# A change to a kernel

A Trainium2 kernel in raw Bass. Each change is traced through the code before it is run; then its result is given, and at the end why.

## The inputs

From the reference program:

~~~python
kernel_name = 'mk_conv_seq_d2_conv_nchw1024_d26d3c'
~~~

The reference program's inputs, by name, type and shape:

~~~text
x: float32 [2, 1024, 64, 64]
L0_conv_w1: float32 [256, 1024, 1, 1]
L0_conv_g1: float32 [256]
L0_conv_b1: float32 [256]
L0_conv_m1: float32 [256]
L0_conv_v1: float32 [256]
L0_conv_w_off: float32 [18, 256, 3, 3]
L0_conv_b_off: float32 [18]
L0_conv_w2: float32 [256, 256, 3, 3]
L0_conv_g2: float32 [256]
L0_conv_b2: float32 [256]
L0_conv_m2: float32 [256]
L0_conv_v2: float32 [256]
L0_conv_w3: float32 [1024, 256, 1, 1]
L0_conv_g3: float32 [1024]
L0_conv_b3: float32 [1024]
L0_conv_m3: float32 [1024]
L0_conv_v3: float32 [1024]
L1_conv_Wt: float32 [512, 1024]
L1_conv_Wp: float32 [512, 1024]
L1_conv_Wg: float32 [512, 1024]
L1_conv_Wz: float32 [1024, 512]
L1_conv_gn_w: float32 [1024]
L1_conv_gn_b: float32 [1024]
~~~

## The kernel

This version passes the check below. Parts that the changes do not touch are left out, as marked.

~~~python
import concourse.bass as bass
from concourse import mybir
import math
fp32 = mybir.dt.float32
f32r = mybir.dt.float32r
i32 = mybir.dt.int32
ALU = mybir.AluOpType
ACT = mybir.ActivationFunctionType
AX = mybir.AxisListType
IMGS, CIN, CMID, SIDE, CP = 2, 1024, 256, 64, 512
PIX = SIDE * SIDE
NPX = 512
CHUNKS = PIX // NPX
ALLC = IMGS * CHUNKS
ROWS = NPX // SIDE
TILES = NPX // 128
KIN, KMID, KCP = CIN // 128, CMID // 128, CP // 128
TAPS = 9
NOFF = 2 * TAPS
# ... lines 20 to 22 left out
VC = TAPS * CMID
VGROUPS = [(j * 512, min(VC, j * 512 + 512)) for j in range(5)]
HALF = PIX // 256
WIDE = (TAPS, 7)
GAMMA = 0.0001
ALPHA2 = [(math.sqrt((2.0 * GAMMA) ** o / math.factorial(o) * math.exp(-2.0 * GAMMA))) ** 2 for o in range(3)]
PAIRS = IMGS * PIX // 256
UNITS = PAIRS * TAPS
PADS = sum((7 if w else 0) + (3 if w < TAPS else 0) for w in WIDE)
GD = 3
GROUPS = 3 * KCP
# ... lines 34 to 37 left out
def tap(u):
    return ORDER[u % TAPS]
def gathers(u):
    return 1 if tap(u) < WIDE[u // TAPS // (PAIRS // IMGS)] else 2
# ... lines 42 to 48 left out
def gather_count(u, i):
    return sum(gathers(v) for v in range(u + 1) if slot_of(v, i) == slot_of(u, i))
ALONE = 4
def shared(p):
    return p >= ALONE
def prod_count(u):
    return u + 1 - ALONE * TAPS
def corner(u, c):
    return 2 + (c if gathers(u) == 1 else (0, 2, 1, 3)[c])
def f_points():
# ... lines 59 to 65 stand in the diff
def p_points(start):
    ends, n = [], start
# ... lines 68 to 74 stand in the diff
P_ENDS = p_points(F_ENDS[-1])
ENDS = F_ENDS + P_ENDS
def sums_due(k):
    return [p for p in range(PAIRS) for e in [next(i for i, n in enumerate(ENDS) if n >= TAPS * p + TAPS)] if e + (2 if e < len(F_ENDS) - 2 else 1) == k]
TAB_OPS = 22
def adds_by(x):
    return max(0, min(64, 3 * (x - 3) // 2, x + 4))
def at_least(eng, sem, value):
    if value > 0:
        eng.wait_ge(sem, value)
def product(nc, out, wh, wl, xh, xl, first, last):
    nc.tensor.matmul(out, wh, xh, start=first, stop=False)
# ... lines 87 to 91 left out
        self.at = 8320
    def put(self, name, shape, dt=fp32, at=None):
        size = 4
        for n in shape[1:]:
            size *= n
        if at is None:
            at = self.at
            self.at += (size + 31) // 32 * 32
        return self.nc.alloc_sbuf_tensor_at(name, shape, dt, offset=at)
    def region(self, size):
        at = self.at
        self.at += size
        return at
def program(nc, d):
    m = Memory(nc)
    KB = 1024
    G_AT = m.region(24 * KB)
    G = [[m.put(f"g{i}_{j}", [128, 4, CMID], at=G_AT + 4 * KB * (2 * j + i)) for j in range(GD)] for i in range(2)]
    A_AT = m.region(8 * KB)
    A = m.put("a", [128, 4, CMID], at=A_AT)
    G[0].append(m.put("g0_3", [128, 4, CMID], at=A_AT + 4 * KB))
    AO_AT = m.region(2 * KB)
    AO = m.put("ao", [128, 2, CMID], at=AO_AT)
    TBL = [m.put(f"tbl{i}", [128, 2, TAPS, 6]) for i in range(3)]
# ... lines 116 to 127 left out
    R1 = m.region(16 * KB)
    W1H, W1L = (m.put(n, [128, KIN * CMID], f32r, at=R1 + i * 8 * KB) for i, n in enumerate(("w1h", "w1l")))
    R2 = m.region(36 * KB)
    XIN = [m.put(f"xin{i}", [128, 2, NPX], at=R2 + 4 * KB * i) for i in range(XR)]
    XH = [m.put(f"xh{i}", [128, 2, NPX], f32r, at=R2 + 4 * KB * (XR + i)) for i in range(XR)]
    XL = [m.put(f"xl{i}", [128, 2, NPX], f32r, at=R2 + 4 * KB * (2 * XR + i)) for i in range(XR)]
    R3 = m.region(54 * KB)
    W2H, W2L = (m.put(n, [128, KMID, VC], f32r, at=R3 + i * 18 * KB) for i, n in enumerate(("w2h", "w2l")))
    VB = [m.put(f"vb{i}", [128, TAPS, CMID], at=R3 + 36 * KB + 9 * KB * i) for i in range(2)]
    R5 = m.region(30 * KB)
    O1H = [m.put(f"o1h{i}", [128, KMID, ROWS + 2, SIDE], f32r, at=R5 + 5 * KB * i) for i in range(3)]
    O1L = [m.put(f"o1l{i}", [128, KMID, ROWS + 2, SIDE], f32r, at=R5 + 5 * KB * (3 + i)) for i in range(3)]
# ... lines 140 to 144 left out
    BASE = m.put("base", [128, 2 * HALF, NOFF])
    BOFF = m.put("boff", [128, HALF, NOFF])
    BASEI = m.put("basei", [128, IMGS, HALF, TAPS])
    OFFS = m.put("offs", [128, HALF, NOFF])
    POS, FLF, GTT = (m.put(n, [128, HALF, NOFF]) for n in ("pos", "flf", "gtt"))
    FLI = m.put("fli", [128, HALF, NOFF], i32)
    TAB = m.put("tab", [128, HALF, TAPS, 6])
    W1R = m.put("w1r", [128, KIN * CMID], at=G_AT)
    W2R = m.put("w2r", [128, KMID, VC], at=G_AT + 8 * KB)
    W3H, W3L = (m.put(n, [128, KMID, CIN], f32r, at=R1 + i * 8 * KB) for i, n in enumerate(("w3h", "w3l")))
    XF = m.put("xf", [128, KIN, NPX], at=R2)
    wl_at = [R2 + 16 * KB, R2 + 24 * KB] + [R3 + 8 * KB * i for i in range(6)] + [R5 + 40 * KB, R5 + 48 * KB, None, R5 + 60 * KB + 128]
    WLH = [m.put(f"wlh{i}", [128, KIN, 128], f32r, at=R2 + 32 * KB if at is None else at) for i, at in enumerate(wl_at)]
    WLL = [m.put(f"wll{i}", [128, KIN, 128], f32r, at=R5 + 56 * KB if at is None else at + 4 * KB) for i, at in enumerate(wl_at)]
    TS = m.put("ts", [128, NPX], at=R3 + 48 * KB)
    GS = m.put("gs", [128, NPX], at=R3 + 50 * KB)
    ACL = m.put("acl", [128, 2, CMID], at=R3 + 52 * KB)
    X1H, X1L = (m.put(n, [128, KIN, NPX], f32r, at=R5 + 16 * KB * i) for i, n in enumerate(("x1h", "x1l")))
    O2H, O2L = (m.put(n, [128, KMID, NPX], f32r, at=R5 + 32 * KB + 4 * KB * i) for i, n in enumerate(("o2h", "o2l")))
    STAGE_AT = [R5 + 68 * KB + 128, R5 + 60 * KB + 128, R5 + 64 * KB + 128]
    STAGE = [m.put(f"stage{i}", [128, 1024], at=at) for i, at in enumerate(STAGE_AT)]
# ... lines 166 to 171 stand in the diff
    YH, YL = (m.put(n, [128, KCP, NPX], f32r, at=R2 + 8 * KB * i) for i, n in enumerate(("yh", "yl")))
    UB = [m.put(f"ub{i}", [128, NPX], at=R5 + 32 * KB + 2 * KB * i) for i in range(2)]
    z_at = [at + 2 * KB * i for g in range(GROUPS) for at in (wl_at[g] or R2 + 32 * KB, wl_at[g] + 4 * KB if wl_at[g] else R5 + 56 * KB) for i in range(2)]
    z_at += [R5 + 2 * KB * i for i in range(16)] + [R5 + 36 * KB, R5 + 38 * KB, R3 + 48 * KB, R3 + 50 * KB, R3 + 52 * KB, AO_AT, STAGE_AT[0]]
    Z = [m.put(f"z{i}", [128, NPX], at=at) for i, at in enumerate(z_at)]
    ZST = m.put("zst", [128, CHUNKS * KIN, 6], at=STAGE_AT[0] + 2 * KB)
    XT = XB + [m.put(f"xt{i}", [128, 2, NPX], at=at + 4 * KB * (i % 4)) for i, at in enumerate([R1] * 4 + [G_AT] * 4 + [R2] * 4)]
    BANK = [nc.alloc_psum_tensor(f"bank{i}", [128, NPX], fp32) for i in range(8)]
    ACC = BANK[0:2]
    RING = [BANK[i] for i in (2, 3, 4, 7)]
# ... lines 182 to 191 left out
    def sem(name):
        used.append(nc.alloc_semaphore(name))
        return used[-1]
    def sems(name, n):
        return [sem(f"{name}{i}") for i in range(n)]
    w1_in, w2_in = sems("w1_in", 4), sems("w2_in", len(VGROUPS))
    wo_in, bn_in, tabc_in, cst_in = (sem(n) for n in ("wo_in", "bn_in", "tabc_in", "cst_in"))
    eps_set, std_done, bn_chain = sem("eps_set"), sem("std_done"), sem("bn_chain")
    bi_step = sem("bi_step")
    pad_set, zero_set, pad_out = sem("pad_set"), sem("zero_set"), sem("pad_out")
    w1h_done, w1l_done, woh_done, wol_done, w2h_done, w2l_done = (sem(n) for n in ("w1h_done", "w1l_done", "woh_done", "wol_done", "w2h_done", "w2l_done"))
    x_in, xh_done, xl_done, x_used = sems("x_in", XR), sem("xh_done"), sem("xl_done"), sem("x_used")
# ... lines 204 to 214 stand in the diff
    gs_done, pg_done, ppg_done, ts_done, t_out = sem("gs_done"), sem("pg_done"), sem("ppg_done"), sem("ts_done"), sem("t_out")
    sums_set, tot_done, totp_done, coef_done = sem("sums_set"), sem("tot_done"), sem("totp_done"), sem("coef_done")
    t_in, u_done, u2_done, yh_done, yl_done = sem("t_in"), sem("u_done"), sem("u2_done"), sem("yh_done"), sem("yl_done")
    z_done, z_ev, y_used, stat_done, ag_done = sem("z_done"), sem("z_ev"), sem("y_used"), sem("stat_done"), sem("ag_done")
    dev_done = sem("dev_done")
    mu_done, var_done, fin_chain, fstd_done, fin_ready = sem("mu_done"), sem("var_done"), sem("fin_chain"), sem("fstd_done"), sem("fin_ready")
    xb_in, sum_done, o_done, out_done = sems("xb_in", len(XT)), sem("sum_done"), sem("o_done"), sems("out_done", 8)
    x_v = d["x"].rearrange("i (k p) n -> i p k n", p=128)
    out_v = d["out"].rearrange("i (k p) n -> i p k n", p=128)
    def stores(img):
        return 2 if WIDE[img] in (0, TAPS) and WIDE[img] else 3 if WIDE[img] else 1
    def vb_count(tiles, b):
        return 16 * sum(stores(i // (CHUNKS * TILES)) for i in range(b, tiles, 2))
# ... lines 228 to 233 left out
    def stage_slot(w):
        return w % 3 if w < 2 + GROUPS - 1 else 0
# ... lines 236 to 243 left out
    def weight_view(w, w3, wl, wz):
        if w < 2:
            return w3[:, w, :]
        if w < 2 + GROUPS:
            return wl[w - 2][:].rearrange("p k c -> p (k c)")
        at = 2 * (w - 2 - GROUPS)
# ... lines 250 to 254 left out
    with nc.Block() as block:
        @block.sync
        def _(sp):
            def load_x(i):
                s, q = divmod(i, 4)
                at_least(sp, xl_done, i - XR + 1)
                sp.dma_start(XIN[i % XR][:], x_v[s // CHUNKS][:, 2 * q:2 * q + 2, s % CHUNKS * NPX:(s % CHUNKS + 1) * NPX]).then_inc(x_in[i % XR], 16)
            def store_v(s, t):
                tile = TILES * s + t
# ... lines 264 to 266 left out
                sp.wait_ge(v_ev, 5 * (tile + 1))
                if w:
                    wide = d["vwide"][img]
                    for dy in range(2):
                        row = HEAD - SIDE * dy
                        dst = wide[row:row + w * PIX].rearrange("(t r) c -> r t c", r=PIX)[px:px + 128, :, CMID * dy:CMID * dy + CMID]
                        sp.dma_start(dst, VB[b][:, 0:w, :]).then_inc(vb_out[b], 16)
                if w < TAPS:
                    dst = d["vone"][img][HEAD:HEAD + (TAPS - w) * PIX].rearrange("(t r) c -> r t c", r=PIX)[px:px + 128]
                    sp.dma_start(dst, VB[b][:, w:TAPS, :]).then_inc(vb_out[b], 16)
            def stage(w):
                if stage_user(w) is not None:
                    sp.wait_ge(wl_done, stage_user(w) + 1)
                src = d["w3"][:, w * CIN:(w + 1) * CIN] if w < 2 else d["wl1"][:, (w - 2) * 1024:(w - 1) * 1024] if w < 2 + GROUPS else \
                    d["wz"][:, (w - 2 - GROUPS) * 1024:(w - 1 - GROUPS) * 1024]
                sp.dma_start(STAGE[stage_slot(w)][:], src).then_inc(st_in[stage_slot(w)], 16)
            for q in range(4):
                cols = slice(512 * q, 512 * q + 512)
                sp.dma_start(W1R[:, cols], d["w1"][:, cols]).then_inc(w1_in[q], 16)
                if q < XR:
                    load_x(q)
            for dst, src in ((BN1, "bn1"), (BN2, "bn2"), (BN3, "bn3")):
                sp.dma_start(dst[:], d[src]).then_inc(bn_in, 16)
            for i in range(XR, 2 * XR):
                load_x(i)
            for j, (lo, hi) in enumerate(VGROUPS):
                if j == 2:
                    load_x(2 * XR)
                sp.dma_start(W2R[:, :, lo:hi], d["w2"][:, :, lo:hi]).then_inc(w2_in[j], 16)
            for dst, src in ((WO, "woff"), (SEL, "sel")):
                sp.dma_start(dst[:], d[src]).then_inc(wo_in, 16)
            for dst, src in ((BASE, "base"), (BOFF, "boff"), (BASEI, "basei")):
                sp.dma_start(dst[:], d[src]).then_inc(tabc_in, 16)
            for dst, src in ((IDENT, "ident"), (ONES, "ones"), (GN, "gn")):
                sp.dma_start(dst[:], d[src]).then_inc(cst_in, 16)
            def table(i):
                img, h = divmod(i, 2)
                sp.wait_ge(tab_done, i + 1)
                sp.dma_start(d["tbl"][img][:, HALF * h:HALF * h + HALF], TAB[:]).then_inc(tab_out, 16)
            def load_xf(n, h):
                if n == 0:
                    sp.wait_ge(x_used, 4 * ALLC)
                else:
                    sp.wait_ge(x1l_done, KIN * (n - 1) + 4 * h + 4)
                    sp.wait_ge(x1_out[h], 16 * n)
                src = x_v[n // CHUNKS][:, 4 * h:4 * h + 4, n % CHUNKS * NPX:(n % CHUNKS + 1) * NPX]
                sp.dma_start(XF[:, 4 * h:4 * h + 4, :], src).then_inc(xf_in[h], 16)
            for s in range(ALLC + 1):
# ... lines 315 to 319 left out
                if s == ALLC - 1:
                    for p in range(2):
                        sp.wait_ge(ao_out, 16 * (p + 1))
                        sp.dma_start(ACL0[:, 2 * p:2 * p + 2, :], d["acc"][p]).then_inc(acl0_in[p], 16)
                    for w in range(2):
                        stage(w)
# ... lines 326 to 328 left out
                if s:
                    for t in range(TILES):
                        store_v(s - 1, t)
                        if t == 0 and 4 * s + 2 * XR + 3 < 4 * ALLC:
                            load_x(4 * s + 2 * XR + 3)
                        if s == ALLC and t == 0:
                            sp.wait_ge(tr_done, TILES)
                            stage(2)
                        if s == ALLC and t:
                            stage(2 + t)
                        if s == ALLC and t == 3:
                            stage(6)
# ... lines 341 to 368 stand in the diff
                at_least(sp, sum_done, 2 * x1_before(j))
                sp.dma_start(XT[slot][:], d["x1"][j // 4][:, 2 * (j % 4):2 * (j % 4) + 2, :]).then_inc(xb_in[slot], 16)
            def store_out(i):
                n, k = i // KIN % CHUNKS, i % KIN
                sp.wait_ge(o_done, i + 1)
                at_least(sp, out_done[i % 8], 16 * (i // 8))
                sp.dma_start(out_v[i // (KIN * CHUNKS)][:, k, n * NPX:(n + 1) * NPX], Z[i % ZRING][:]).then_inc(out_done[i % 8], 16)
            for h in range(2):
                sp.wait_ge(x1_out[h], 16 * ALLC)
            for j in range(len(XB)):
# ... lines 379 to 383 left out
            sp.wait_ge(z_done, IMGS * ZT)
# ... lines 385 to 391 left out
            for b in range(8):
                sp.wait_ge(out_done[b], 16 * IMGS * ZT // 8)
        @block.gpsimd
        def _(pool):
            nc.gpsimd.memset(AO[:], 0.0).then_inc(pad_set, 1)
            def pads():
                pool.wait_ge(pad_set, 1)
                for img in range(IMGS):
                    w = WIDE[img]
                    if w:
                        t, end = d["vwide"][img], w * PIX + HEAD
                        for dst in (t[0:HEAD, 0:CMID], t[0:HEAD - SIDE, CMID:2 * CMID], t[end:end + 96, 0:CMID], t[end + 96:end + FOOT, 0:CMID],
                                    t[end - SIDE:end, CMID:2 * CMID], t[end:end + 96, CMID:2 * CMID], t[end + 96:end + FOOT, CMID:2 * CMID]):
                            pool.dma_start(dst, AO[0:dst.shape[0], 0, :]).then_inc(pad_out, 16)
                    if w < TAPS:
                        t, end = d["vone"][img], (TAPS - w) * PIX + HEAD
                        for dst in (t[0:HEAD], t[end:end + 96], t[end + 96:end + FOOT]):
# ... lines 409 to 415 stand in the diff
            pads()
            for u in range(UNITS):
                p, t = divmod(u, TAPS)
                img = p // (PAIRS // IMGS)
                if u == 0:
                    for b in range(2):
                        pool.wait_ge(vb_out[b], vb_count(TILES * CHUNKS, b))
                    pool.wait_ge(pad_out, 16 * PADS)
                    load_tbl(0)
                    load_tbl(1)
                if p == PAIRS // IMGS and t == 0:
                    for b in range(2):
                        pool.wait_ge(vb_out[b], vb_count(TILES * ALLC, b))
                if t == 0:
                    pool.wait_ge(tbl_in[p % 3], 16 * (p // 3 + 1))
                for i in (1, 0):
                    g, slot = g_in[i][slot_of(u, i)], G[i][slot_of(u, i)]
                    if u == WIDER_FROM + GD:
                        pool.wait_ge(wl_done, 2 + GROUPS)
# ... lines 435 to 447 left out
            pool.wait_ge(g_used[0], UNITS)
# ... lines 449 to 452 left out
        @block.scalar
        def _(act):
            def gather(u):
                p, t = divmod(u, TAPS)
                if t == 0:
                    act.wait_ge(tbl_in[p % 3], 16 * (p // 3 + 1))
                slot = G[1][slot_of(u, 1)]
                act.wait_ge(g_in[1][slot_of(u, 1)], 16 * gather_count(u, 1))
                for c in range(4):
# ... lines 462 to 467 stand in the diff
                    act.dma_start(d["acc"][p], AO[:]).then_inc(ao_out, 16)
            def split_high(w):
                act.wait_ge(st_in[stage_slot(w)], 16 * stage_count(w))
                if w == 0:
                    act.wait_ge(x_used, 4 * ALLC)
                if w == 4:
                    act.wait_ge(v_done, 5 * TILES * ALLC)
                if w == 8:
                    for b in range(2):
# ... lines 477 to 483 stand in the diff
                    act.wait_ge(w3_done, KIN * ALLC)
                nc.scalar.activation(weight_high(w), STAGE[stage_slot(w)][:], ACT.Copy).then_inc(wh_done, 1)
            def x_high(i):
                act.wait_ge(x_in[i % XR], 16 * (i // XR + 1))
                at_least(act, x_used, i - XR + 1)
                nc.scalar.activation(XH[i % XR][:], XIN[i % XR][:], ACT.Copy).then_inc(xh_done, 1)
            def o1(s):
                r, rp = s % 3, (s - 1) % 3
                act.wait_ge(x_used, 4 * s + 4)
# ... lines 493 to 505 left out
            def v_evict(s, t):
                tile = TILES * s + t
# ... lines 508 to 511 left out
            def o2(n):
                if n == 0:
                    act.wait_ge(yp_done, ALLC - 2)
                if n == 1:
                    act.wait_ge(op_done, ALLC)
                act.wait_ge(tr_done, TILES * (n + 1))
# ... lines 518 to 546 left out
            for s in range(ALLC + 2):
                for i in range(4 * s + XR, 4 * s + XR + 3):
                    if i < 4 * ALLC:
                        x_high(i)
                if s == 0:
                    act.wait_ge(bn_chain, 9)
                if s == ALLC:
                    for w in range(2):
                        split_high(w)
                if s < ALLC:
# ... lines 557 to 562 stand in the diff
                    o2(0)
                if s == 0:
                    w2_high(0)
                    w2_high(1)
                if 4 * s + XR + 3 < 4 * ALLC:
                    x_high(4 * s + XR + 3)
                if s == 0:
                    for j in range(2, len(VGROUPS)):
                        w2_high(j)
                    act.wait_ge(wo_in, 32)
                    act.wait_ge(zero_set, 1)
# ... lines 574 to 582 stand in the diff
                    nc.scalar.activation(Y[1][:], YP[0:OFFM, :].rearrange("p (r c) -> p r c", c=SIDE), ACT.Copy).then_inc(y_done, 1)
# ... lines 584 to 595 stand in the diff
                    x1_pair(0, 2 * (s - ALLC) + 1)
# ... lines 597 to 602 stand in the diff
                elif n:
                    act.wait_ge(mm_done, GROUPS * n)
                elif k == 0:
                    act.wait_ge(w3_done, KIN)
                    act.wait_ge(yp_done, ALLC)
                    act.wait_ge(v_done, 5 * TILES * ALLC)
                act.wait_ge(x1_done, KIN * n + k + 1)
                nc.scalar.activation(X1H[:, k, :], XF[:, k, :], ACT.Copy).then_inc(x1h_done, 1)
            def g_evict(j):
                act.wait_ge(mm_done, 3 * j + 1)
                at_least(act, ppg_done, j)
                if j == 0:
                    for b in range(2):
                        act.wait_ge(vb_out[b], vb_count(TILES * ALLC, b))
# ... lines 617 to 625 left out
            def p_gather(c, q, first):
                i = GROUPS * c + q
                at = P_ENDS[i - 1] if i else F_ENDS[-1]
                for u in range(at, min(at + 1, P_ENDS[i])) if first else range(at + 1, P_ENDS[i]):
                    if shared(u // TAPS):
                        gather(u)
# ... lines 632 to 639 left out
                if zc == 0 and k == 0:
                    for h in range(2):
                        act.wait_ge(x1_out[h], 16 * ALLC)
                    act.wait_ge(x1l_done, KIN * ALLC)
                if zc and k < KCP - 1:
                    act.wait_ge(y_used, (KCP - 1) * (zc - 1) + k + 1)
                elif zc:
                    act.wait_ge(z_done, KIN * zc)
                nc.scalar.activation(YH[:, k, :], TB[:, k, :], ACT.Identity, bias=COEF[zc // CHUNKS][:, 0:1]).then_inc(yh_done, 1)
            for k in range(KIN):
# ... lines 650 to 656 stand in the diff
                for q in range(10):
                    if n < ALLC and q == 4:
                        o2(n)
                    p_gather(c, q, True)
                    if q % 3 == 0 and KCP * c + q // 3:
# ... lines 662 to 670 stand in the diff
                    p_gather(c, q, False)
                    if q % 3 == 0 and KCP * c + q // 3:
                        store_t(KCP * c + q // 3 - 1)
                    if n < ALLC and q == 8:
                        store_x1(n, 0)
                    if n == ALLC and q == 4:
                        for k in range(KCP):
                            y_scale(0, k)
                        for k in range(KCP):
                            y_high(0, k)
                    if n == ALLC and q in (3, 5, 6, 7):
                        split_high(2 + GROUPS + (3, 5, 6, 7).index(q))
# ... lines 683 to 686 left out
                for q in (10, 11):
# ... lines 688 to 690 left out
                    store_sums(len(F_ENDS) + GROUPS * c + q)
# ... lines 692 to 724 left out
        def _(v):
            def add_products(u, t, p, h):
                slot = G[1][slot_of(u, 1)][:].rearrange("p a c -> p (a c)")
                acc = A[:, 2:4, :].rearrange("p a c -> p (a c)")
                steps = (TAPS - 1) * (p - ALONE) + t
# ... lines 730 to 733 left out
                if t == 0:
                    at_least(v, fold_done, p)
                    nc.vector.tensor_tensor(acc, slot[:, 0:2 * CMID], slot[:, 2 * CMID:4 * CMID], ALU.add).then_inc(g_used[1], 1)
                elif h == 0:
                    v.wait_ge(g_used[1], u)
                    nc.vector.tensor_tensor(acc, acc, slot[:, 0:2 * CMID], ALU.add).then_inc(half_done, 1)
                else:
                    v.wait_ge(half_done, steps)
                    nc.vector.tensor_tensor(acc, acc, slot[:, 2 * CMID:4 * CMID], ALU.add).then_inc(g_used[1], 1)
            def corner_sum(u, i, c, t, p):
                slot, w = G[i][slot_of(u, i)], corner(u, c)
                acc, scale = A[:, 2 * i + c % 2, :], TBL[p % 3][:, i, tap(u), w:w + 1]
                if c == 0:
                    v.wait_ge(g_in[i][slot_of(u, i)], 16 * gather_count(u, i))
                if t == 0 and c < 2:
                    at_least(v, fold_done, p)
                    nc.vector.tensor_scalar(acc, slot[:, c, :], scale, None, ALU.mult).then_inc(a_done[i], 1)
# ... lines 751 to 755 left out
                ins = nc.vector.scalar_tensor_tensor(out=acc, in0=slot[:, c, :], scalar=scale, in1=acc, op0=ALU.mult, op1=ALU.add)
# ... lines 757 to 760 left out
            def gather(u):
                p, t = divmod(u, TAPS)
                if t == 0:
                    v.wait_ge(tbl_in[p % 3], 16 * (p // 3 + 1))
                if shared(p):
                    for c in range(3):
                        corner_sum(u, 0, c, t, p)
                    add_products(u, t, p, 0)
                    corner_sum(u, 0, 3, t, p)
                    add_products(u, t, p, 1)
                else:
                    for c in range(4):
                        for i in range(2):
                            corner_sum(u, i, c, t, p)
                if t == TAPS - 1:
                    fold(p, u)
            def fold(p, u):
                if p == 0:
                    v.wait_ge(pad_out, 16 * PADS)
                at_least(v, ao_out, 16 * p)
# ... lines 781 to 784 left out
                if not shared(p):
                    v.wait_ge(a_done[1], 3 * u + 3)
                nc.vector.tensor_tensor(AO[:, 1, :], A[:, 2, :], A[:, 3, :], ALU.add).then_inc(fold_done, 1)
            def f_gather(s, point):
                i = 7 * s + point
                for u in range(F_ENDS[i - 1] if i else 0, F_ENDS[i]):
                    gather(u)
            def p_gather(c, q, first):
                i = GROUPS * c + q
                at = P_ENDS[i - 1] if i else F_ENDS[-1]
                for u in range(at, min(at + 1, P_ENDS[i])) if first else range(at + 1, P_ENDS[i]):
                    gather(u)
            def split_low(w):
                v.wait_ge(wh_done, w + 1)
                nc.vector.tensor_tensor(weight_low(w), STAGE[stage_slot(w)][:], weight_high(w).bitcast(fp32), ALU.subtract).then_inc(wl_done, 1)
# ... lines 800 to 819 left out
            def tables(i):
                img, h = divmod(i, 2)
                count = TAB_OPS * i
                def link(ins):
                    nonlocal count
                    count += 1
                    ins.then_inc(tab_chain, 1)
                    v.wait_ge(tab_chain, count)
                if i == 0:
                    v.wait_ge(tabc_in, 48)
                at_least(v, tab_out, 16 * i)
                v.wait_ge(off_done, 4 * i + 4)
                link(nc.vector.tensor_tensor(POS[:], OFFS[:], BOFF[:], ALU.add))
                link(nc.vector.tensor_tensor(POS[:], BASE[:, HALF * h:HALF * h + HALF, :], POS[:], ALU.add))
                link(nc.vector.tensor_scalar(POS[:], POS[:], -1.0, float(SIDE), ALU.max, ALU.min))
                link(nc.vector.tensor_copy(FLI[:], POS[:]))
                link(nc.vector.tensor_copy(FLF[:], FLI[:]))
                link(nc.vector.tensor_tensor(GTT[:], FLF[:], POS[:], ALU.subtract))
                link(nc.vector.tensor_scalar(GTT[:], GTT[:], 0.0, None, ALU.is_gt))
                link(nc.vector.tensor_tensor(FLF[:], FLF[:], GTT[:], ALU.subtract))
                link(nc.vector.tensor_tensor(POS[:], POS[:], FLF[:], ALU.subtract))
                link(nc.vector.tensor_scalar(GTT[:], POS[:], -1.0, 1.0, ALU.mult, ALU.add))
                link(nc.vector.scalar_tensor_tensor(out=GTT[:], in0=FLF[:], scalar=0.0, in1=GTT[:], op0=ALU.is_ge, op1=ALU.mult))
                link(nc.vector.scalar_tensor_tensor(out=GTT[:], in0=FLF[:], scalar=SIDE - 1.0, in1=GTT[:], op0=ALU.is_le, op1=ALU.mult))
                link(nc.vector.scalar_tensor_tensor(out=POS[:], in0=FLF[:], scalar=SIDE - 2.0, in1=POS[:], op0=ALU.is_le, op1=ALU.mult))
                fy, fx = (FLF[:].rearrange("p t (k c) -> p t k c", c=2)[:, :, :, c] for c in range(2))
                hi, lo = (a[:].rearrange("p t (k c) -> p t k c", c=2) for a in (POS, GTT))
                for c, (a, b) in enumerate(((lo, lo), (hi, lo), (lo, hi), (hi, hi))):
                    link(nc.vector.tensor_tensor(TAB[:, :, :, 2 + c], a[:, :, :, 0], b[:, :, :, 1], ALU.mult))
                ix = GTT[:].rearrange("p t o -> p (t o)")[:, 0:HALF * TAPS].rearrange("p (t k) -> p t k", k=TAPS)
                ints = TAB[:].bitcast(i32)
                link(nc.vector.tensor_scalar(ix, fy, float(SIDE), None, ALU.mult))
                link(nc.vector.tensor_tensor(ix, ix, fx, ALU.add))
                link(nc.vector.tensor_tensor(ix, ix, BASEI[:, img], ALU.add))
                link(nc.vector.tensor_copy(ints[:, :, :, 0], ix))
                link(nc.vector.tensor_scalar(ix, ix, float(SIDE), None, ALU.add))
                nc.vector.tensor_copy(ints[:, :, :, 1], ix).then_inc(tab_done, 1)
# ... lines 857 to 895 left out
            for s in range(ALLC + 2):
# ... lines 897 to 899 left out
                if s == ALLC:
                    for w in range(2):
                        split_low(w)
                f_gather(s, 0)
                if s < ALLC:
                    o1_low(s)
                f_gather(s, 1)
# ... lines 907 to 918 left out
                for point in (2, 3):
                    f_gather(s, point)
# ... lines 921 to 924 left out
                if s == ALLC + 1:
                    split_low(3)
                f_gather(s, 4)
                if s >= ALLC:
                    residual_pair(0, 2 * (s - ALLC))
                if s >= 2:
                    at = (s - 2) % 4 * TILES
                    v.wait_ge(op_done, s - 1)
                    nc.vector.tensor_copy(OFFS[:, at:at + TILES, :], OP[:, 0:TILES * NOFF].rearrange("p (t o) -> p t o", o=NOFF)).then_inc(off_done, 1)
                f_gather(s, 5)
                if s % 4 == 1 and 5 <= s < ALLC:
                    tables((s - 5) // 4)
                f_gather(s, 6)
                if s >= ALLC:
                    residual_pair(0, 2 * (s - ALLC) + 1)
                if s == ALLC:
                    split_low(2)
# ... lines 942 to 962 left out
                for i in range(3):
                    ins = nc.vector.tensor_scalar(COEF[img][:, i:i + 1], PT[:, 3 * img + i:3 * img + i + 1], ALPHA2[i], None, ALU.mult)
                ins.then_inc(coef_done, 1)
            def y_square(zc, k):
                v.wait_ge(u_done, KCP * zc + k + 1)
                nc.vector.tensor_tensor(TB[:, k, :], UB[k % 2][:], TB[:, k, :], ALU.mult).then_inc(u2_done, 1)
            def y_low(zc, k):
                v.wait_ge(yh_done, KCP * zc + k + 1)
                nc.vector.scalar_tensor_tensor(out=YL[:, k, :], in0=TB[:, k, :], scalar=COEF[zc // CHUNKS][:, 0:1], in1=YH[:, k, :].bitcast(fp32),
                                               op0=ALU.add, op1=ALU.subtract).then_inc(yl_done, 1)
# ... lines 973 to 980 stand in the diff
                    if n < ALLC and q == 5:
                        o2_low(n)
                    p_gather(c, q, True)
                    if q % 3 == 2:
# ... lines 985 to 995 stand in the diff
                    if n == ALLC and q == 4:
                        for k in range(KCP):
                            y_square(0, k)
                        for k in range(KCP):
                            y_low(0, k)
                    if n == ALLC and q in (3, 5, 6, 7):
                        split_low(2 + GROUPS + (3, 5, 6, 7).index(q))
                for q in (10, 11):
                    if n < ALLC:
# ... lines 1005 to 1065 left out
        def _(pe):
            def conv1(s, q):
# ... lines 1068 to 1073 left out
                for kk in range(2):
                    k = 2 * q + kk
                    for c in range(KMID):
                        at = k * CMID + 128 * c
                        last = product(nc, ACC[c][:], W1H[:, at:at + 128], W1L[:, at:at + 128], XH[i % XR][:, kk, :], XL[i % XR][:, kk, :], k == 0, k == KIN - 1)
                last.then_inc(x_used, 1)
            def taps(s, t):
                tile, r = TILES * s + t, s % 3
# ... lines 1082 to 1109 left out
            def select(s):
                pe.wait_ge(ys_done, s + 1)
                at_least(pe, off_done, s)
                for t in range(TILES):
                    for dx in range(3):
                        last = nc.tensor.matmul(OP[:, t * NOFF:(t + 1) * NOFF], Y[dx][:].rearrange("p r c -> p (r c)")[:, 128 * t:128 * t + 128],
                                                SEL[:, dx, :], start=dx == 0, stop=dx == 2)
                last.then_inc(op_done, 1)
            def transposes(n, i):
                if n == 0 and i == 0:
                    pe.wait_ge(cst_in, 48)
                    pe.wait_ge(o1_done, KMID * ALLC)
                if n == 1 and i == 0:
# ... lines 1123 to 1134 stand in the diff
                high, low = o2_tiles(n)
                if n == 0 and i == 0:
                    pe.wait_ge(wl_done, 2)
                if i == 0:
                    pe.wait_ge(o2l_done, KMID * (n + 1))
                if n == CHUNKS + 1 and i == 0:
                    pe.wait_ge(coef_done, 1)
                for o in (2 * i, 2 * i + 1):
                    at_least(pe, xr_done, KIN * n + o - 3 if n else o - 1)
                    for k in range(KMID):
# ... lines 1145 to 1147 left out
            for s in range(ALLC + 2):
# ... lines 1149 to 1153 left out
                if s == ALLC:
                    for i in range(TILES):
# ... lines 1156 to 1173 left out
            def project(c, q, k):
                wh, wl = WLH[q][:, k, :], WLL[q][:, k, :]
                return product(nc, RING[(GROUPS * c + q) % 4][:], wh, wl, X1H[:, k, :], X1L[:, k, :], k == 0, k == KIN - 1)
# ... lines 1177 to 1179 left out
            for c in range(ALLC):
                n = c + 1
                for q in range(10):
                    ring_free(GROUPS * c + q)
# ... lines 1184 to 1198 left out
                for q in (10, 11):
                    ring_free(GROUPS * c + q)
# ... lines 1201 to 1228 left out
            for zc in range(ALLC):
                if zc == 0:
                    for j in range(GROUPS * ALLC, GROUPS * ALLC + 4):
                        ring_free(j)
                    pe.wait_ge(xr_done, KIN * ALLC)
                for m in range(KIN):
                    i = KIN * zc + m
                    if zc == 0 and m % 2 == 0:
                        pe.wait_ge(wl_done, 2 + GROUPS + m // 2 + 1)
# ... lines 1238 to 1254 left out
def build(nc, d):
    def dram(name, shape):
        return nc.dram_tensor(name, shape, fp32, kind="Internal").ap()
    d["vwide"] = [dram(f"vwide{i}", [HEAD + w * PIX + FOOT, 2 * CMID]) if w else None for i, w in enumerate(WIDE)]
    d["vone"] = [dram(f"vone{i}", [HEAD + (TAPS - w) * PIX + FOOT, CMID]) if w < TAPS else None for i, w in enumerate(WIDE)]
    d["tbl"] = [dram(f"tbl_d{i}", [128, 2 * HALF, TAPS, 6]) for i in range(IMGS)]
    d["acc"] = [dram(f"acc{p}", [128, 2, CMID]) for p in range(PAIRS)]
# ... lines 1262 to 1264 left out
def kernel(**inputs):
# ... lines 1266 to 1275 left out
    w1 = per_part(g["L0_conv_w1"].reshape(CMID, CIN).T).reshape(128, -1)
    wo = g["L0_conv_w_off"].reshape(NOFF, KMID, 128, 3, 3).transpose(2, 1, 3, 4, 0).reshape(128, 6, 54)
    w2 = g["L0_conv_w2"].reshape(CMID, KMID, 128, TAPS).transpose(2, 1, 3, 0).reshape(128, KMID, VC)
    w3 = per_part(g["L0_conv_w3"].reshape(CIN, CMID).T).reshape(128, -1)
# ... lines 1280 to 1287 left out
    tap = np.arange(TAPS)
    base = np.stack([(px // SIDE)[:, :, None] + tap // 3 - 1, (px % SIDE)[:, :, None] + tap % 3 - 1], -1)
    rows = np.stack([HEAD + PIX * np.where(tap < w, tap, tap - w) for w in WIDE])
    arrays = {
        "x": g["x"].reshape(IMGS, CIN, PIX), "w1": w1, "woff": wo, "w2": w2, "w3": w3, "wl1": l1, "wz": wz,
        "ident": np.eye(128, dtype=F), "sel": sel.reshape(OFFM, 3, NOFF), "base": base.reshape(128, -1, NOFF).astype(F),
        "basei": np.broadcast_to(rows[:, None, :], (128, IMGS, HALF, TAPS)).astype(F),
        "boff": np.broadcast_to(g["L0_conv_b_off"], (128, HALF, NOFF)), "ones": np.ones((128, 128), F),
# ... lines 1296 to 1304 left out
~~~

## The check

Each version is built for the chip and then run in the instruction-level simulator with its race detector on. The run must end, and the outputs must be finite and agree with the reference within bounds. A version can fail by a data race, a semaphore race, a deadlock, NaN or inf, wrong values, a read of memory that it has not written, or a refusal by the build. The simulator fills memory that was never written with NaN and refuses most reads of bytes that still belong to an earlier tile.

## Change 1, to the kernel above

~~~diff
--- before.py
+++ after.py
@@ -59,7 +59,7 @@
     ends, n = [], 0
     for s in range(ALLC + 2):
         for point in range(7):
-            if s == 9 and point > 2 or 10 <= s < 15 and point or s == 15 and point in (1, 3):
+            if s == 9 and point > 2 or 10 <= s < 15 and point or s == 15 and point in (1, 3) or s == 17 and point in (1, 3, 5):
                 n += 1
             ends.append(n)
     return ends
@@ -68,7 +68,7 @@
     for c in range(ALLC):
         first = n
         for q in range(GROUPS):
-            n = min(UNITS, first + 2 * TAPS * (q + 1) // GROUPS)
+            n = min(UNITS, first + (2 * TAPS if c else 2 * TAPS - 3) * (q + 1) // GROUPS)
             ends.append(n)
     return ends
 F_ENDS = f_points()
@@ -166,6 +166,7 @@
     ACL0 = m.put("acl0", [128, TILES, CMID], at=STAGE_AT[2])
     O2H0, O2L0 = (m.put(n, [128, KMID, NPX], f32r, at=R5 + at * KB) for n, at in (("o2h0", 5), ("o2l0", 20)))
     G[1].append(m.put("g1_3", [128, 4, CMID], at=STAGE_AT[0]))
+    ACL1 = m.put("acl1", [128, TILES, CMID], at=R5 + 32 * KB)
     WZH, WZL = m.put("wzh", [128, KIN, KCP, 128], f32r, at=R1), m.put("wzl", [128, KIN, KCP, 128], f32r, at=G_AT)
     XB = [m.put(f"xb{i}", [128, 2, NPX], at=G_AT + 16 * KB + 4 * KB * i) for i in range(2)]
     TB = m.put("tb", [128, KCP, NPX], at=A_AT)
@@ -204,11 +205,11 @@
     o1_done, o1h_done, o1l_done, halo_h, halo_l = (sem(n) for n in ("o1_done", "o1h_done", "o1l_done", "halo_h", "halo_l"))
     v_done, v_ev, vb_out = sem("v_done"), sem("v_ev"), sems("vb_out", 2)
     yp_done, y_done, ys_done, op_done, off_done = (sem(n) for n in ("yp_done", "y_done", "ys_done", "op_done", "off_done"))
-    tab_chain, tab_done, tab_out = sem("tab_chain"), sem("tab_done"), sem("tab_out")
+    tab_chain, tab_done, tab_out, tab_last = sem("tab_chain"), sem("tab_done"), sem("tab_out"), sem("tab_last")
     tbl_in, g_in, g_used = sems("tbl_in", 3), [sems(f"g{i}_in", GD + 1) for i in range(2)], sems("g_used", 2)
     prod_done, a_done, half_done, fold_done, ao_out = sem("prod_done"), sems("a_done", 2), sem("half_done"), sem("fold_done"), sem("ao_out")
     st_in, wh_done, wl_done = sems("st_in", 3), sem("wh_done"), sem("wl_done")
-    acl0_in = sems("acl0_in", 2)
+    acl0_in, acl1_in = sems("acl0_in", 2), sems("acl1_in", 2)
     acl_in, tr_done, o2_done, o2h_done, o2l_done = sem("acl_in"), sem("tr_done"), sem("o2_done"), sem("o2h_done"), sem("o2l_done")
     xf_in, w3_done, xr_done, x1_done, x1_out = sems("xf_in", 2), sem("w3_done"), sem("xr_done"), sem("x1_done"), sems("x1_out", 2)
     x1h_done, x1l_done, k_done, mm_done = sem("x1h_done"), sem("x1l_done"), sem("k_done"), sem("mm_done")
@@ -341,28 +342,32 @@
                 if s > 4 and s % 4 == 2:
                     table((s - 6) // 4)
             def load_acl(p):
-                if p == 2:
+                if p == 4:
                     for b in range(2):
                         sp.wait_ge(vb_out[b], vb_count(TILES * ALLC, b))
                 sp.wait_ge(ao_out, 16 * (p + 1))
                 sp.wait_ge(tr_done, 2 * p)
                 sp.dma_start(ACL[:], d["acc"][p]).then_inc(acl_in, 16)
-            for w in range(7, 12):
+            for p in (2, 3):
+                if p == 2:
+                    sp.wait_ge(op_done, ALLC)
+                sp.wait_ge(ao_out, 16 * (p + 1))
+                sp.dma_start(ACL1[:, 2 * p - 4:2 * p - 2, :], d["acc"][p]).then_inc(acl1_in[p - 2], 16)
+            for w in range(7, 13):
                 stage(w)
             for c in range(ALLC):
                 n = c + 1
-                if c == 0:
-                    stage(12)
                 if n < ALLC:
-                    load_acl(2 * n)
+                    if n > 1:
+                        load_acl(2 * n)
                     for h in range(2):
                         load_xf(n, h)
-                    load_acl(2 * n + 1)
+                    if n > 1:
+                        load_acl(2 * n + 1)
                 else:
                     for w in range(2 + GROUPS, 6 + GROUPS):
                         stage(w)
                 if c == 0:
-                    table(3)
                     stage(13)
             def load_x1(j):
                 slot = x1_slot(j)
@@ -409,7 +414,10 @@
                             pool.dma_start(dst, AO[0:dst.shape[0], 0, :]).then_inc(pad_out, 16)
             def load_tbl(p):
                 img, k = divmod(p, PAIRS // IMGS)
-                pool.wait_ge(tab_out, 16 * (2 * img + k // (HALF // 2) + 1))
+                if 2 * img + k // (HALF // 2) < 3:
+                    pool.wait_ge(tab_out, 16 * (2 * img + k // (HALF // 2) + 1))
+                else:
+                    pool.wait_ge(tab_last, 16)
                 at_least(pool, fold_done, p - 2)
                 pool.dma_start(TBL[p % 3][:], d["tbl"][img][:, 2 * k:2 * k + 2]).then_inc(tbl_in[p % 3], 16)
             pool.wait_ge(o1_done, KMID * 3)
@@ -462,6 +470,14 @@
                     w = corner(u, c)
                     ins = nc.scalar.activation(slot[:, c, :], slot[:, c, :], ACT.Copy, scale=TBL[p % 3][:, 1, tap(u), w:w + 1])
                 ins.then_inc(prod_done, 1)
+            def f_gather(s, point):
+                i = 7 * s + point
+                for u in range(F_ENDS[i - 1] if i else 0, F_ENDS[i]):
+                    if shared(u // TAPS):
+                        gather(u)
+            def table():
+                act.wait_ge(tab_done, 4)
+                act.dma_start(d["tbl"][1][:, HALF:2 * HALF], TAB[:]).then_inc(tab_last, 16)
             def store_sums(k):
                 for p in sums_due(k):
                     act.wait_ge(fold_done, p + 1)
@@ -477,7 +493,7 @@
                         act.wait_ge(vb_out[b], vb_count(TILES * ALLC, b))
                 if w == 10:
                     act.wait_ge(op_done, ALLC)
-                    act.wait_ge(tab_out, 16 * 4)
+                    act.wait_ge(tab_last, 16)
                 if w == 1 + GROUPS:
                     act.wait_ge(wl_done, GROUPS)
                 if w == 2 + GROUPS:
@@ -557,6 +573,7 @@
                     o1(s)
                 back, tiles = 2 <= s, 1 <= s <= ALLC
                 store_sums(7 * s)
+                f_gather(s, 0)
                 if tiles:
                     v_evict(s - 1, 0)
                 if s == ALLC:
@@ -574,9 +591,11 @@
                     nc.scalar.activation(WOA[:, :, 0:54], WO[:], ACT.Copy)
                     nc.scalar.activation(WOB[:, :, 0:54], WO[:], ACT.Copy).then_inc(woh_done, 1)
                 store_sums(7 * s + 1)
+                f_gather(s, 1)
                 if tiles:
                     v_evict(s - 1, 1)
                 store_sums(7 * s + 2)
+                f_gather(s, 2)
                 if back:
                     act.wait_ge(yp_done, s - 1)
                     at_least(act, op_done, s - 2)
@@ -584,12 +603,15 @@
                 if s == ALLC + 1:
                     split_high(3)
                 store_sums(7 * s + 3)
+                f_gather(s, 3)
                 store_sums(7 * s + 4)
+                f_gather(s, 4)
                 if tiles:
                     v_evict(s - 1, 2)
                 if s >= ALLC:
                     x1_pair(0, 2 * (s - ALLC))
                 store_sums(7 * s + 5)
+                f_gather(s, 5)
                 if tiles:
                     v_evict(s - 1, 3)
                 if s >= ALLC:
@@ -597,6 +619,7 @@
                 if s == ALLC:
                     split_high(2)
                 store_sums(7 * s + 6)
+                f_gather(s, 6)
             def x1_high(n, k):
                 if n and k < KIN - 1:
                     act.wait_ge(k_done, (KIN - 1) * (n - 1) + k + 1)
@@ -650,7 +673,7 @@
                 x1_high(0, k)
             for h in range(2):
                 store_x1(0, h)
-            for w in range(4, 10):
+            for w in range(4, 8):
                 split_high(w)
             for c in range(ALLC):
                 n = c + 1
@@ -662,9 +685,15 @@
                         t_evict(KCP * c + q // 3 - 1)
                     if q % 3 == 1:
                         g_evict(KCP * c + q // 3)
-                    if c == 0 and q == 3:
-                        for w in range(10, 2 + GROUPS):
+                    if c == 0 and q in (1, 2):
+                        split_high(7 + q)
+                    if c == 0 and q == 2:
+                        table()
+                    if c == 0 and q == 4:
+                        for w in range(10, 1 + GROUPS):
                             split_high(w)
+                    if c == 0 and q == 6:
+                        split_high(1 + GROUPS)
                     if n < ALLC and q >= 7:
                         x1_pair(n, q - 7)
                     store_sums(len(F_ENDS) + GROUPS * c + q)
@@ -973,8 +1002,9 @@
             v.wait_ge(sums_set, IMGS)
             for k in range(KIN):
                 x1_low(0, k)
-            for w in range(4, 10):
+            for w in range(4, 8):
                 split_low(w)
+            tables(3)
             for c in range(ALLC):
                 n = c + 1
                 for q in range(10):
@@ -985,11 +1015,13 @@
                         taylor(KCP * c + q // 3)
                     if c == CHUNKS and q == 3:
                         coefficients(0)
-                    if c == 0 and q == 2:
-                        tables(3)
-                    if c == 0 and q == 3:
-                        for w in range(10, 2 + GROUPS):
+                    if c == 0 and q in (1, 2):
+                        split_low(7 + q)
+                    if c == 0 and q == 4:
+                        for w in range(10, 1 + GROUPS):
                             split_low(w)
+                    if c == 0 and q == 6:
+                        split_low(1 + GROUPS)
                     if n < ALLC and 6 <= q <= 9:
                         residual_pair(n, q - 6)
                     p_gather(c, q, False)
@@ -1123,12 +1155,12 @@
                     pe.wait_ge(off_done, ALLC)
                 if i == 0:
                     at_least(pe, xr_done, KIN * n)
-                if i % 2 == 0 and n:
-                    pe.wait_ge(acl_in, 16 * (2 * n + i // 2 - 1))
+                if i % 2 == 0 and n > 1:
+                    pe.wait_ge(acl_in, 16 * (2 * n + i // 2 - 3))
                 elif i % 2 == 0:
-                    pe.wait_ge(acl0_in[i // 2], 16)
+                    pe.wait_ge((acl0_in, acl1_in)[n][i // 2], 16)
                 for k in range(KMID):
-                    tile = ACL[:, i % 2, 128 * k:128 * k + 128] if n else ACL0[:, i, 128 * k:128 * k + 128]
+                    tile = ACL[:, i % 2, 128 * k:128 * k + 128] if n > 1 else (ACL0, ACL1)[n][:, i, 128 * k:128 * k + 128]
                     last = nc.tensor.transpose(transpose_bank(n, k)[:, 128 * i:128 * i + 128], tile, IDENT[:])
                 last.then_inc(tr_done, 1)
             def expand_pair(n, i):
~~~

### Trace

1. Hunks in order.
   - `f_points`: three more units at s=17, points 1, 3, 5.
   - `p_points`: 15 units instead of 18 for c=0.
   - New `ACL1` at R5+32 KB, and semaphores `tab_last`, `acl1_in`.
   - SP: `load_acl` begins at p=4; ACL1 loads for p=2, 3; table(3) is gone.
   - Pool: `load_tbl` waits on `tab_last` for the last quarter.
   - Act: `f_gather` and `table()` are defined; the w==10 wait becomes `tab_last`; `f_gather` calls are added.
   - Act and vector: weight splits 8 to 13 are spread over q=1, 2, 4, 6; tables(3) moves before the c loop.
   - PE: transposes for n=1 read ACL1; `acl_in` thresholds shift by two loads.

2. Unit counts. The old F phase gave 4 (s=9) + 30 (s=10..14) + 2 (s=15) = 36 = ALONE*TAPS. The new one gives 39, so units 36, 37, 38 belong to p=4, t=0..2, which is `shared`. P starts at 39; c=0 ends at 39+15=54, the same 54 as the old 36+18. Then 18 per c reaches 288 at c=13. No unit is lost or repeated, since act and vector both use F_ENDS and P_ENDS.

3. Because unit 36 is shared, the vector engine needs products from act inside the F phase. Act now runs `gather(u)` in `f_gather` only when `shared`, so `prod_done` counts 1, 2, 3, and `prod_count(36)` = 1, `prod_count(38)` = 3. The next is unit 39 in p_gather with count 4, which matches. The wait itself in `add_products` is left out (lines 730 to 733).

4. Can act and vector block each other at s=17? Act reaches `f_gather(17,1)` after `o1` and `v_evict` are past (`tiles` is false at 17). Unit 36 needs `tbl_in[1]` >= 32 and its pool gather, whose slot was freed by an earlier unit. Unit 37 comes after act's Y copy (`yp_done` 16, `op_done` 15) and `split_high(3)`. OP 15 needs only off_done from vector's s=16. Unit 38 comes after act's `x1_pair(0, 2)`; vector has run `residual_pair(0, 2)` before point 5. Every act wait seen here is met by vector work before the matching point.

5. Sums. Pair 3 ends at s=15, point 3, index 108, and is stored at k=110 as before. Pair 4 ends at n=45: 39+15*5//12=45 at q=4, so `store_sums` at q=5, after vector's unit 44 at q=4. Act's unit 45 at q=5 does not wait for that fold; vector's unit 45 waits for `fold_done` 4 or 5 of its own engine. The fold of pair 5 waits `ao_out` 80, which act gives at q=5, ahead of unit 53 at q=11.

6. ACL1 bytes: 4*256*4 = 4 KB at R5+32..36 KB, exactly O2H. O1H/O1L end at R5+30 KB, X1H/X1L at R5+32 KB. What was allocated at 30 KB and up (lines 140 to 144) is left out. `if p == 2: sp.wait_ge(op_done, ALLC)` orders the load after the last select, the same wait act's `o2` uses for n=1. Could the table buffers lie there, which tables(3) may still be reading? They total 2304+1152+1152+1152+3456+1152+3456 = 13824 bytes. If they end at the first stage slot, R5+60 KB+128, they begin near R5+46.6 KB; the w==10 wait on the table guards R5+40 KB and beyond. That is an inference from the overlay, not a printed address.

7. ACL1 first read: PE waits `acl1_in[i // 2]` >= 16, one DMA per semaphore; p=2 fills indices 0:2, p=3 fills 2:4, and `ACL1[:, i]` follows. Index `(acl0_in, acl1_in)[n]` is reached only for n <= 1. The next writer of those bytes, `o2(1)`, waits `tr_done` >= 8, after all four reads.

8. ACL counts: n=2, i=0 waits 16*(4+0-3)=16, given by p=4; i=2 waits 32, p=5. Last, n=15, i=2: 16*28, and loads 4..31 are 28. `load_acl(4)` waits `tr_done` 8, then p=5 waits 10, by which p=4 has landed and been read. ACL's overlay on VB1 is guarded by the `vb_out` wait, now at p==4.

9. tables(3). It waits `off_done` 16, incremented at s=17, and `tab_out` 48, given by SP at s=6, 10, 14. `tab_chain` starts at 66; the links count 22, so nothing shifts. Act's `table()` waits `tab_done` 4 and posts `tab_last` 16. Pool: p>=24 gives 3, so those wait `tab_last`; earlier ones need at most 48 of `tab_out`, which still arrives. split_high(10) waits `tab_last` after act issued that DMA at q=2, so there is no self-block. Any unseen wait for `tab_out` 64 would hang; none is printed.

10. Split order is 4..7, 8, 9, 10..12, 13 on both engines, so `wh_done`/`wl_done` counts hold. SP: stage(11) and stage(12) reuse the slots of w=8 and 9, which vector clears at q=1 and 2. stage(13) reuses w=12's slot, cleared at q=4, after load_xf(1,*), which needs x1 of n=0 only. split_high(13) waits `wl_done` 12, so w=10, 11 have left the slots it overwrites. The printed `stage_slot` agrees; `stage_user` is left out.

11. Does PE starve? Group q uses w=q+2. Act's g_evict(0) at q=1 needs group 0 (w=2); g_evict(1) at q=4 needs group 3 (w=5); g_evict(2) at q=7 needs group 6 (w=8, split at q=1). w=13 is needed at group 11 and split at q=6. `o2(1)` at q=4 now precedes splits 10..12, but the transposes it awaits must already lie before group 7, because RING bank reuse there needs g_evict(1), issued after it. PE's own weight waits are left out.

12. Pool waits `wl_done` 14 at `u == WIDER_FROM + GD`. Vector formerly finished unit 40 before split 13; it now finishes unit 46 (39+7). A value of 41 to 46 for that sum would be a cycle; a value at the pair boundary, 45+3=48, would not. `WIDER_FROM` is not printed, so this stays an open risk, with no fault shown.

13. Weighing: no printed line yields a race, wrong count or cycle. The riskiest new access is the ACL1 load over R5+32 KB, closed by `sp.wait_ge(op_done, ALLC)` before it and `tr_done` after it. The leftover risk is a hang through the later split of w=13. The forecast is that the version will pass.

Verdict before the run: it passes the check (chance of passing: 79 in 100).

### Result

The version passed the check.

## Why change 1 passed

A near version deadlocked:

~~~text
DeadlockException: Deadlock detected!
simulate(): machine quiescent with 9 timeline(s) still parked — deadlock:
  Core 0: DVE waits for ACT, ACT waits for DVE.
  Core 0: DVE is stuck at I-10191 (EventSemaphore, just before kernel.py:761): prod_done (Sem163) is 0 and must be >= 1. ACT I-5267 (Activation, kernel.py:471) would add 1, but comes 8 instructions after I-5255, where ACT is stuck; 251 more instructions would add to it.
  Core 0: ACT is stuck at I-5255 (Activation, kernel.py:544): xr_done (Sem186) is 4 and must be >= 5. DVE I-10216 (TensorScalarPtr, kernel.py:891) would add 1, but comes 15 instructions after I-10191, where DVE is stuck; 123 more instructions would add to it.
[cut]
~~~

From that version to this one:

~~~diff
--- before.py
+++ after.py
@@ -574,4 +574,5 @@
                 back, tiles = 2 <= s, 1 <= s <= ALLC
                 store_sums(7 * s)
+                f_gather(s, 0)
                 if tiles:
                     v_evict(s - 1, 0)
@@ -591,7 +592,9 @@
                     nc.scalar.activation(WOB[:, :, 0:54], WO[:], ACT.Copy).then_inc(woh_done, 1)
                 store_sums(7 * s + 1)
+                f_gather(s, 1)
                 if tiles:
                     v_evict(s - 1, 1)
                 store_sums(7 * s + 2)
+                f_gather(s, 2)
                 if back:
                     act.wait_ge(yp_done, s - 1)
@@ -601,5 +604,7 @@
                     split_high(3)
                 store_sums(7 * s + 3)
+                f_gather(s, 3)
                 store_sums(7 * s + 4)
+                f_gather(s, 4)
                 if tiles:
                     v_evict(s - 1, 2)
@@ -607,4 +612,5 @@
                     x1_pair(0, 2 * (s - ALLC))
                 store_sums(7 * s + 5)
+                f_gather(s, 5)
                 if tiles:
                     v_evict(s - 1, 3)
@@ -613,8 +619,6 @@
                 if s == ALLC:
                     split_high(2)
-                if s > ALLC:
-                    for point in range(6):
-                        f_gather(s, point)
                 store_sums(7 * s + 6)
+                f_gather(s, 6)
             def x1_high(n, k):
                 if n and k < KIN - 1:
~~~

The easiest break was the order of ACT's program against DVE's at s=17. The change puts units 36, 37 and 38 at points 1, 3 and 5 of s=17. They belong to pair 4, so `shared(p)` holds, and DVE waits on `prod_done` for products that ACT's `gather(u)` makes. `prod_count(36)` is 1.

The near version ran all `f_gather(s, point)` calls after ACT's `x1_pair` calls. At s=17, `x1_pair(0, 2)` needs `xr_done` >= 5. By the code's order the next increment likely comes from `residual_pair(0, 2)`, which DVE runs after `f_gather(s, 4)`. DVE was already parked in unit 36: its message shows `prod_done` 0, needed >= 1, while ACT stood at `xr_done` 4. Each waited for an increment lying later in the other's program.

In the passing version `f_gather(s, 1)` and `f_gather(s, 3)` stand before ACT's `x1_pair(0, 2 * (s - ALLC))`, so units 36 and 37 are scaled without that wait. `f_gather(s, 5)` stands after it, but DVE runs `residual_pair(0, 2 * (s - ALLC))` before its own point 5, so unit 38 closes too.

The rule comes from the code and the message: each engine meets its waits in program order, so a product must precede any ACT wait that DVE satisfies only after consuming that product.

The trace in hindsight. The forecast was right. Step 4 decided it, comparing ACT's and DVE's order point by point, though step 13 ranked the ACL1 load as riskier.

Step 4 is false at "needs only off_done from vector's s=16": ACT's wait is `op_done` 15, so `select(14)`, which waits `ys_done` 15 and `off_done` 14; the 14th `off_done` comes at s=15.

Step 5 is imprecise at "fold_done 4 or 5": unit 45 is pair 5, so it waits 5.

Steps 3, 4, 6, 10, 11 and 12 leaned on left-out lines, among them the `x1_pair` body, the table buffers' addresses, `stage_user` and `WIDER_FROM`. The pass settles step 12's doubt about a cycle and step 9's about an unseen `tab_out` wait of 64, in the simulator; the chip was not run.

To carry over. When work shared by two in-order engines moves into an earlier phase, list both engines' programs side by side and check that each producer call stands before any wait that the consumer satisfies only after using that product.
